# Two pre-normalized graph layers: distance-weighted aggregation, then symmetrically normalized convolution

A Trainium2 kernel in raw Bass, and a series of changes to it. Each change is traced through the code, then its result is given.

The kernel walks eight row blocks of `adj` as turns, each of eight column blocks taken in `ORDER`; the sync engine loads blocks into `raw`, the tensor engine transposes them into `turned_ps`, and the scalar engine copies them to `kept`. The vector engine cuts each block and, together with scalar logarithms and exponentials, forms the weights in `wt`, which the tensor engine multiplies with `msg` into `acc0` for the first layer. The second layer needs `support` of finished rows: `mix_once` uses columns already known, other blocks go to the DRAM tensor `spill` and come back through `late` for `mix_late` and the closing `END` jobs, and the sums are added into `mixed` or `mix_end`. Each engine runs its own instruction stream, and counted semaphores order reads, writes and buffer reuse, with `Turn.blocks` and `Turn.tally` computing many of the counts.

## The reference

~~~python
import numpy as np
import jax
import jax.numpy as jnp
def _softmax(x, axis=-1):
    return jax.nn.softmax(x, axis=axis)
def _gelu(x):
    return jax.nn.gelu(x, approximate=True)
def _silu(x):
    return jax.nn.silu(x)
def _sigmoid(x):
    return jax.nn.sigmoid(x)
def _layernorm(x, axis=-1, eps=1e-05):
    m = jnp.mean(x, axis=axis, keepdims=True)
    v = jnp.var(x, axis=axis, keepdims=True)
    return (x - m) / jnp.sqrt(v + eps)
def _scatter_add(tgt, idx, src, axis=0):
    return tgt.at[idx].add(src)
def _segment_sum(src, seg, n):
    return jax.ops.segment_sum(src, seg, n)
kernel_name = 'mk_adj_preln_d2_adj_r2_e70964'
def setup_inputs(seed: int=0):
    np.random.seed(seed)
    _w = jnp.asarray
    def _rec_inputs():
        import jax
        import jax.numpy as jnp
        _gk = jax.random.key(seed)
        x = -0.0005207 + 1.001 * jax.random.normal(jax.random.fold_in(_gk, 1), (4096, 128), jnp.float32)
        _a = jax.random.bernoulli(jax.random.fold_in(_gk, 2), 0.00195312, (4096, 4096))
        _a = jnp.logical_or(_a, jnp.swapaxes(_a, -1, -2))
        _a = jnp.logical_or(_a, jnp.eye(4096, dtype=bool))
        _af = _a.astype(jnp.float32)
        _af = _af * jax.random.uniform(jax.random.fold_in(_gk, 3), (4096, 4096), jnp.float32, 0.05, 2.05)
        adj = _af
        return (x, adj)
    x, adj = _rec_inputs()
    def _L0_gnn_setup():
        import jax, jax.numpy as jnp
        import numpy as np
        N = 4096
        D = 128
        CUTOFF = 1.0
        MU = 1.0
        SIGMA = 0.5
        def sensitivity(r, mu, sigma):
            return jnp.exp(-(1.0 / r - 1.0 / mu) ** 2 / (2.0 * sigma * sigma))
        key = jax.random.key(seed)
        k_z, k_d, k_w = jax.random.split(key, 3)
        z = jax.random.normal(k_z, (N, D), dtype=jnp.float32)
        dist_matrix = jax.random.uniform(k_d, (N, N), dtype=jnp.float32) * 2.0 + 0.05
        W = jax.random.normal(k_w, (D, D), dtype=jnp.float32)
        B = jnp.zeros((D,), dtype=jnp.float32)
        return {'z': z, 'dist_matrix': dist_matrix, 'W': W, 'B': B}
    _L0_gnn_all = _L0_gnn_setup()
    _L0_gnn_in = {k: v for k, v in _L0_gnn_all.items() if k in ('W', 'B')}
    del _L0_gnn_all
    def _L1_gnn_setup():
        import jax, jax.numpy as jnp
        import numpy as np
        N = 4096
        D_IN = 128
        D_OUT = 128
        key = jax.random.key(seed)
        k1, k2, k3 = jax.random.split(key, 3)
        x = jax.random.normal(k1, (N, D_IN), dtype=jnp.float32)
        adj = jax.random.uniform(k2, (N, N), dtype=jnp.float32)
        W = jax.random.normal(k3, (D_OUT, D_IN), dtype=jnp.float32) * (1.0 / np.sqrt(D_IN))
        return {'x': x, 'adj': adj, 'W': W}
    _L1_gnn_all = _L1_gnn_setup()
    _L1_gnn_in = {k: v for k, v in _L1_gnn_all.items() if k in ('W',)}
    del _L1_gnn_all
    return {'x': x, 'adj': adj, 'L0_gnn_W': _L0_gnn_in['W'], 'L0_gnn_B': _L0_gnn_in['B'], 'L1_gnn_W': _L1_gnn_in['W']}
def reference(x, adj, L0_gnn_W, L0_gnn_B, L1_gnn_W):
    import jax
    import jax.numpy as jnp
    def _L0_gnn_ref(z, dist_matrix, W, B):
        import jax, jax.numpy as jnp
        import numpy as np
        N = 4096
        D = 128
        CUTOFF = 1.0
        MU = 1.0
        SIGMA = 0.5
        def sensitivity(r, mu, sigma):
            return jnp.exp(-(1.0 / r - 1.0 / mu) ** 2 / (2.0 * sigma * sigma))
        msg = z @ W + B
        sens = sensitivity(dist_matrix, MU, SIGMA)
        weights = jnp.where(dist_matrix < CUTOFF, sens, 0.0)
        return weights @ msg
    def _L1_gnn_ref(x, adj, W):
        import jax, jax.numpy as jnp
        import numpy as np
        N = 4096
        D_IN = 128
        D_OUT = 128
        A_hat = adj + jnp.eye(adj.shape[0], dtype=adj.dtype)
        d_inv_sqrt = jnp.sum(A_hat, axis=1) ** (-0.5)
        A_norm = d_inv_sqrt[:, None] * A_hat * d_inv_sqrt[None, :]
        support = x @ W.T
        out = A_norm @ support
        return jax.nn.relu(out)
    h = jnp.maximum(_layernorm(x, axis=-1), 0.0)
    x = x + _L0_gnn_ref(h, adj, L0_gnn_W, L0_gnn_B)
    h = jnp.maximum(_layernorm(x, axis=-1), 0.0)
    x = x + _L1_gnn_ref(h, adj, L1_gnn_W)
    return x
_drawn_inputs = setup_inputs
def setup_inputs(seed=0):
    import zlib
    import numpy as np
    out = dict(_drawn_inputs(seed))
    spreads = {'L0_gnn_B': (0.0, 0.435)}
    factors = {}
    for name, (base, spread) in spreads.items():
        noise = np.random.default_rng([zlib.crc32(name.encode()), seed]).standard_normal(out[name].shape)
        drawn = base * np.exp(spread * noise) if base else spread * noise
        out[name] = jnp.asarray(drawn.astype(out[name].dtype))
    for name, factor in factors.items():
        out[name] = (out[name] * factor).astype(out[name].dtype)
    return out
~~~

## The kernel

This version passes the check below.

~~~python
from contextlib import ExitStack
import concourse.bass as bass
from concourse import mybir
P = 128
F32 = mybir.dt.float32
ALU = mybir.AluOpType
ACT = mybir.ActivationFunctionType
AX_X = mybir.AxisListType.X
EPS = 1e-5
CUTOFF = 1.0
LN_GUARD = 2.0 ** -30
G = 8
ORDER = [0, 1, 3, 4, 7, 2, 5, 6]
PHASES = [(0, 1, 0), (1, 2, 0), (3, 3, 3), (6, 2, 6)]
LATE = {
    0: [],
    3: [(3, 0, 0, True, False, 0), (4, 0, 1, False, False, 0), (5, 0, 2, False, True, 0)],
    6: [(1, 0, 3, True, False, 0), (2, 0, 4, False, True, 0), (3, 1, 3, True, False, 0), (4, 1, 4, False, True, 0),
        (5, 2, 3, True, False, 0), (5, 2, 4, False, True, 0), (6, 0, 5, True, True, 0), (7, 1, 5, True, True, 1),
        (7, 2, 5, True, True, 0)],
}
SHARE = {0: 0, 3: 1, 6: 3}
ADDS = {
    0: [],
    3: [(6, 0, 0), (7, "once", None)],
    6: [(3, 0, 0), (5, 1, 0), (6, 2, 0), (7, 0, 0), (G, "once", None), (G, 1, 1), (G, 2, 0)],
}
LATE_SLOTS = 3
RAW, KEPT, WTS = 4, 4, 4
AHEAD = 3
MUL_LAG = 3
def stored(known, slot=None):
    return [int(c >= known and slot in (None, p % KEPT)) for p, c in enumerate(ORDER)]
def at_once(known):
    return [int(c < known) for c in ORDER]
def per_step(items, known):
    return [sum(min(i[0], G - 1) == p for i in items[known]) for p in range(G)]
class Turn:
    def __init__(self, first, w, known):
        self.first, self.w, self.known = first, w, known
        self.row = first + w
    def blocks(self, p, per=1):
        return (self.first * G + p) * per + self.w * (G * per)
    def tally(self, events, p=0):
        before = sum(sum(events(k)) * n for f, n, k in PHASES if f < self.first)
        return before + self.w * sum(events(self.known)) + sum(events(self.known)[:p])
def build(nc, x, adj, w0, b0, w1, out):
    N, D = x.shape
    ROWS = N // G
    T = ROWS // P
    NT = N // P
    NB = G * G
    ctx = ExitStack()
    with ctx:
        def sb(name, shape):
            return ctx.enter_context(nc.sbuf_tensor(name, shape, F32))
        def ps(name, shape):
            return ctx.enter_context(nc.psum_tensor(name, shape, F32))
        def sem(name):
            return ctx.enter_context(nc.semaphore(name))
        spill = nc.dram_tensor("adj_t_spill", [G, G + 1, P, T, ROWS], F32, kind="Internal").ap()
        ident = sb("ident", [P, P])
        ones_row = sb("ones_row", [1, P])
        w0_sb = sb("w0_sb", [D, D])
        w1_sb = sb("w1_sb", [D, D])
        w1t = sb("w1t", [D, D])
        b_row = sb("b_row", [1, D])
        b_all = sb("b_all", [P, D])
        x1 = sb("x1", [P, NT, D])
        msg = sb("msg", [P, NT, D])
        support = sb("support", [P, NT, D])
        mixed = sb("mixed", [D, G, ROWS])
        raw = sb("raw", [P, RAW, T, ROWS])
        kept = sb("kept", [P, KEPT, T, ROWS])
        late = sb("late", [P, LATE_SLOTS, T, ROWS])
        wt = sb("wt", [P, WTS, T, ROWS])
        x1t = sb("x1t", [D, ROWS])
        x1_now = sb("x1_now", [P, T, D])
        hid = sb("hid", [P, T, D])
        hid_t = sb("hid_t", [D, ROWS])
        bn = sb("bn", [P, NT, 6])
        mv = sb("mv", [P, NT, 2])
        var0 = sb("var0", [P, NT])
        rs0 = sb("rs0", [P, NT])
        tmp0 = sb("tmp0", [P, NT])
        rowpart = sb("rowpart", [P, T, G])
        pows = sb("pows", [P, 2, T])
        inv = sb("inv", [P, 2, T])
        tmp1 = sb("tmp1", [P, 2, T])
        scale = sb("scale", [P, T])
        dinv = sb("dinv", [P, NT])
        mix_end = sb("mix_end", [D, 2, ROWS])
        fin = sb("fin", [P, 2, T, D])
        turned_ps = ps("turned_ps", [P, T, ROWS])
        acc0 = ps("acc0", [D, ROWS])
        acc_once = ps("acc_once", [D, ROWS])
        acc_late = ps("acc_late", [D, ROWS])
        side = ps("side", [P, ROWS])
        x_loaded = sem("x_loaded")
        w_loaded = sem("w_loaded")
        raw_loaded = [sem(f"raw_loaded{i}") for i in range(RAW)]
        spilled = [sem(f"spilled{i}") for i in range(KEPT)]
        late_loaded = [sem(f"late_loaded{i}") for i in range(LATE_SLOTS)]
        out_written = [sem(f"out_written{i}") for i in range(2)]
        ident_zeroed = sem("ident_zeroed")
        ident_done = sem("ident_done")
        turned = sem("turned")
        copied = sem("copied")
        summed = sem("summed")
        cut_done = sem("cut_done")
        ln_done = sem("ln_done")
        inv_done = sem("inv_done")
        quad_done = sem("quad_done")
        wt_done = sem("wt_done")
        acc0_done = sem("acc0_done")
        once_done = sem("once_done")
        late_done = sem("late_done")
        added = sem("added")
        x1_kept = sem("x1_kept")
        rows_summed = sem("rows_summed")
        x1t_copied = sem("x1t_copied")
        x1_turned = sem("x1_turned")
        x1_done = sem("x1_done")
        stats_done = sem("stats_done")
        moments_done = sem("moments_done")
        pows_done = sem("pows_done")
        pows_ln = sem("pows_ln")
        pows_exp = sem("pows_exp")
        newton = sem("newton")
        dinv_done = sem("dinv_done")
        scale_done = sem("scale_done")
        hid_done = sem("hid_done")
        hid_turned = sem("hid_turned")
        hid_t_done = sem("hid_t_done")
        sup_multiplied = sem("sup_multiplied")
        sup_done = sem("sup_done")
        small_mm = sem("small_mm")
        small_copied = sem("small_copied")
        bn_all = sem("bn_all")
        mv_all = sem("mv_all")
        var_all = sem("var_all")
        ln_all = sem("ln_all")
        exp_all = sem("exp_all")
        newton_all = sem("newton_all")
        h0_done = sem("h0_done")
        h0_turned = sem("h0_turned")
        h0_t_done = sem("h0_t_done")
        m_multiplied = sem("m_multiplied")
        msg_done = sem("msg_done")
        end_mixed = sem("end_mixed")
        end_added = sem("end_added")
        mix_turned = sem("mix_turned")
        out_summed = sem("out_summed")
        out_relu = sem("out_relu")
        out_done = sem("out_done")
        adj_blocks = adj.rearrange("(g a p) (c j) -> g c p a j", a=T, p=P, j=ROWS)
        x_rows = x.rearrange("(t p) d -> p t d", p=P)
        out_rows = out.rearrange("(g a p) d -> g p a d", a=T, p=P)
        NUM_ADDS = sum(n * len(ADDS[k]) for _, n, k in PHASES)
        NUM_LATE = sum(n * len(LATE[k]) for _, n, k in PHASES)
        LAST_KNOWN = PHASES[-1][2]
        END = [(r, c) for rows in (range(T), range(T, G)) for c in range(LAST_KNOWN, G) for r in rows]
        def turns(eng, turn, phases):
            for first, n, known in phases:
                if n == 1:
                    turn(Turn(first, 0, known))
                else:
                    with eng.Fori(0, n) as w:
                        turn(Turn(first, w, known))
        block = ctx.enter_context(nc.Block())
        @block.sync
        def _(sp):
            def load(t, p, n):
                if n >= RAW:
                    sp.wait_ge(cut_done, t.blocks(p - RAW + 1))
                sp.dma_start(raw[:, p % RAW], adj_blocks[t.row + p // G, ORDER[p % G]]).then_inc(raw_loaded[p % RAW], 16)
            def store(t, p):
                sp.wait_ge(copied, t.blocks(p + 1, 2))
                sp.dma_start(spill[t.row, 1 + ORDER[p]], kept[:, p % KEPT]).then_inc(spilled[p % KEPT], 16)
            def load_late(t, j):
                _, r, c, _, _, _ = LATE[t.known][j]
                jobs = t.tally(lambda k: per_step(LATE, k)) + j
                freed = jobs - LATE_SLOTS + 2 if j >= LATE_SLOTS else t.tally(lambda k: per_step(LATE, k)) + 1
                sp.wait_ge(late_done, freed)
                sp.dma_start(late[:, j % LATE_SLOTS], spill[t.w * SHARE[t.known] + r, 1 + c]).then_inc(late_loaded[j % LATE_SLOTS], 16)
            def wait_spilled(first):
                for slot in range(KEPT):
                    sp.wait_ge(spilled[slot], 16 * sum(n * sum(stored(k, slot)) for f, n, k in PHASES if f < first))
            def turn(t, last=False):
                jobs = LATE[t.known]
                for p in range(G):
                    if not (last and p + AHEAD >= G):
                        load(t, p + AHEAD, t.first * G + p + AHEAD)
                    if stored(t.known)[p]:
                        store(t, p)
                    for j, job in enumerate(jobs):
                        if job[0] == p + 1:
                            load_late(t, j)
            sp.dma_start(x1[:, 0:NT // 2], x_rows[:, 0:NT // 2]).then_inc(x_loaded, 16)
            sp.dma_start(x1[:, NT // 2:NT], x_rows[:, NT // 2:NT]).then_inc(x_loaded, 16)
            first = Turn(0, 0, 0)
            load(first, 0, 0)
            sp.dma_start(w0_sb[:], w0).then_inc(w_loaded, 16)
            sp.dma_start(w1_sb[:], w1).then_inc(w_loaded, 16)
            sp.dma_start(b_row[:], b0.rearrange("(a d) -> a d", a=1)).then_inc(w_loaded, 16)
            for n in range(1, AHEAD):
                load(first, n, n)
            for phase in PHASES[:-1]:
                wait_spilled(phase[0])
                turns(sp, turn, [phase])
            f, n, known = PHASES[-1]
            wait_spilled(f)
            turn(Turn(f, 0, known))
            turn(Turn(f, 1, known), last=True)
            wait_spilled(G)
            for j, (r, c) in enumerate(END):
                sp.wait_ge(late_done, NUM_LATE + j - LATE_SLOTS + 2)
                slot = (NUM_LATE + j) % LATE_SLOTS
                sp.dma_start(late[:, slot], spill[r, 1 + c]).then_inc(late_loaded[slot], 16)
            for r in range(G):
                sp.wait_ge(out_done, r + 1)
                sp.dma_start(out_rows[r], fin[:, r % 2]).then_inc(out_written[r % 2], 16)
            for b in range(2):
                sp.wait_ge(out_written[b], 16 * (G // 2))
        @block.gpsimd
        def _(pool):
            nc.gpsimd.memset(ident[:], 0.0).then_inc(ident_zeroed, 1)
            nc.gpsimd.memset(ones_row[:], 1.0).then_inc(x1_kept, 1)
            pool.wait_ge(ident_zeroed, 1)
            nc.gpsimd.affine_select(out=ident[:], in_=ident[:], compare_op=ALU.not_equal, fill=1.0, base=0,
                                    pattern=[[-1, P]], channel_multiplier=1).then_inc(ident_done, 1)
            nc.gpsimd.memset(mixed[:, 0:G // 2], 0.0).then_inc(once_done, 1)
            nc.gpsimd.memset(mixed[:, G // 2:G - 1], 0.0).then_inc(late_done, 1)
            nc.gpsimd.memset(mixed[:, G - 1:G], 0.0).then_inc(added, 1)
            with pool.Fori(0, G) as g:
                pool.wait_ge(x1_done, g + 1)
                nc.gpsimd.tensor_copy(x1[:, bass.ds(g * T, T), :], x1_now[:]).then_inc(x1_kept, 1)
        @block.tensor
        def _(pe):
            def turn_tile(t, p, q):
                n = t.first * G + p
                if q == 0:
                    pe.wait_ge(raw_loaded[p % RAW], (n // RAW + 1) * 16 + t.w * (16 * G // RAW))
                if q % 2 == 0 and n >= 1:
                    pe.wait_ge(copied, t.blocks(p - 1, 2) + q // 2 + 1)
                for a in range(T):
                    last = nc.tensor.transpose(turned_ps[:, q, a * P:(a + 1) * P],
                                               raw[:, p % RAW, a, q * P:(q + 1) * P], ident[:])
                if q % 2 == 1:
                    last.then_inc(turned, 1)
            def multiply_weights(t, p, tiles):
                c = ORDER[p % G]
                for q in tiles:
                    if q == 0:
                        pe.wait_ge(wt_done, t.blocks(p + 1))
                        if p == 0 and t.first >= 1:
                            pe.wait_ge(x1t_copied, t.row)
                    mm = nc.tensor.matmul(acc0[:], msg[:, c * T + q, :], wt[:, p % WTS, q, :],
                                          start=(p % G == 0 and q == 0), stop=(p % G == G - 1 and q == T - 1))
                    if q == T - 1:
                        mm.then_inc(acc0_done, 1)
            def mix_once(t, p):
                c, known = ORDER[p], at_once(t.known)
                begins, ends = sum(known[:p]) == 0, sum(known[p + 1:]) == 0
                pe.wait_ge(copied, t.blocks(p + 1, 2))
                if begins:
                    pe.wait_ge(added, t.tally(lambda k: per_step(ADDS, k)) + 1)
                if c == t.known - 1:
                    pe.wait_ge(sup_done, t.known)
                for q in range(T):
                    mm = nc.tensor.matmul(acc_once[:], support[:, c * T + q, :], kept[:, p % KEPT, q, :],
                                          start=(begins and q == 0), stop=(ends and q == T - 1))
                mm.then_inc(once_done, 1)
            def mix_late(t, j):
                _, r, c, begins, ends, bank = LATE[t.known][j]
                slot = j % LATE_SLOTS
                before = sum(n * len(LATE[k]) for f, n, k in PHASES if f < t.first) // LATE_SLOTS
                turn_loads = len(LATE[t.known]) // LATE_SLOTS
                pe.wait_ge(late_loaded[slot], (before + j // LATE_SLOTS + 1) * 16 + t.w * (16 * turn_loads))
                if c == t.known - 1:
                    pe.wait_ge(sup_done, t.known)
                if bank == 1:
                    pe.wait_ge(sup_done, t.row)
                if begins:
                    own = [i for i, a in enumerate(ADDS[t.known]) if a[2] == bank]
                    sums = [i for i, job in enumerate(LATE[t.known]) if job[3] and job[5] == bank]
                    k = sums.index(j)
                    pe.wait_ge(added, t.tally(lambda k: per_step(ADDS, k)) + 1 + (own[k - 1] + 1 if k else 0))
                acc = (acc_late, side)[bank]
                for q in range(T):
                    mm = nc.tensor.matmul(acc[:], support[:, c * T + q, :], late[:, slot, q, :],
                                          start=(begins and q == 0), stop=(ends and q == T - 1))
                mm.then_inc(late_done, 1)
            def turn_x1(g):
                pe.wait_ge(x1t_copied, g + 1)
                for a in range(T):
                    last = nc.tensor.transpose(side[:, a * P:(a + 1) * P], x1t[:, a * P:(a + 1) * P], ident[:])
                last.then_inc(x1_turned, 1)
            def turn_hid(g):
                pe.wait_ge(hid_done, g + 1)
                for a in range(T):
                    last = nc.tensor.transpose(side[:, a * P:(a + 1) * P], hid[:, a, :], ident[:])
                last.then_inc(hid_turned, 1)
            def multiply_support(g):
                pe.wait_ge(hid_t_done, g + 1)
                for a in range(T):
                    mm = nc.tensor.matmul(side[:, a * P:(a + 1) * P], hid_t[:, a * P:(a + 1) * P], w1t[:],
                                          start=True, stop=True)
                mm.then_inc(sup_multiplied, 1)
            def turn(t):
                for p in range(G):
                    n = t.first * G + p
                    for q in range(T):
                        turn_tile(t, p, q)
                    if t.first == 0:
                        turn_h0(p)
                        if n >= MUL_LAG:
                            multiply_weights(t, p - MUL_LAG, range(T))
                        multiply_msg(p)
                    if t.first >= 1 and p == 4:
                        turn_hid(t.row - 1)
                    if p >= 1 and at_once(t.known)[p - 1]:
                        mix_once(t, p - 1)
                    jobs = [j for j, job in enumerate(LATE[t.known]) if job[0] == p]
                    if jobs:
                        mix_late(t, jobs[0])
                    if t.first >= 1 and p == 3:
                        turn_x1(t.row - 1)
                    if t.first >= 1:
                        multiply_weights(t, p - MUL_LAG, range(T))
                    if t.first >= 1 and p == 4:
                        multiply_support(t.row - 1)
                    if jobs[1:]:
                        mix_late(t, jobs[1])
            pe.wait_ge(ident_done, 1)
            pe.wait_ge(x1_kept, 1)
            pe.wait_ge(w_loaded, 48)
            nc.tensor.matmul(acc_once[:, 0:D], ones_row[:], b_row[:], start=True, stop=True)
            nc.tensor.transpose(acc_late[:, 0:D], w1_sb[:], ident[:]).then_inc(small_mm, 1)
            pe.wait_ge(small_copied, 1)
            def turn_h0(p):
                c = ORDER[p]
                pe.wait_ge(h0_done, p + 1)
                for a in range(T):
                    last = nc.tensor.transpose(acc_once[:, a * P:(a + 1) * P], support[:, c * T + a, :], ident[:])
                last.then_inc(h0_turned, 1)
            def multiply_msg(p):
                pe.wait_ge(h0_t_done, p + 1)
                if p >= 1:
                    pe.wait_ge(msg_done, p)
                for a in range(T):
                    last = nc.tensor.matmul(acc_late[:, a * P:(a + 1) * P], hid_t[:, a * P:(a + 1) * P], w0_sb[:],
                                            start=True, stop=True)
                last.then_inc(m_multiplied, 1)
            turns(pe, turn, PHASES)
            def mix_end_block(j):
                r, c = END[j]
                i = NUM_LATE + j
                pe.wait_ge(late_loaded[i % LATE_SLOTS], (i // LATE_SLOTS + 1) * 16)
                if j == 0:
                    pe.wait_ge(copied, 2 * NB)
                if r >= T and c == LAST_KNOWN:
                    pe.wait_ge(end_added, r - T + 1)
                for q in range(T):
                    mm = nc.tensor.matmul(turned_ps[:, r % T, :], support[:, c * T + q, :],
                                          late[:, i % LATE_SLOTS, q, :],
                                          start=(c == LAST_KNOWN and q == 0), stop=(c == G - 1 and q == T - 1))
                mm.then_inc(late_done, 1)
            def turn_out(r):
                pe.wait_ge(end_added, r + 1)
                if r >= 2:
                    pe.wait_ge(out_summed, r - 1)
                bank = (acc_once, acc_late)[r % 2]
                for a in range(T):
                    last = nc.tensor.transpose(bank[:, a * P:(a + 1) * P], mix_end[:, r % 2, a * P:(a + 1) * P],
                                               ident[:])
                last.then_inc(mix_turned, 1)
            end = Turn(G, 0, G)
            for p in range(MUL_LAG):
                multiply_weights(end, p - MUL_LAG, range(T))
            outs = 0
            for j, (r, c) in enumerate(END):
                if j == T:
                    pe.wait_ge(sup_done, G)
                mix_end_block(j)
                if j == 0:
                    turn_x1(G - 1)
                if j == 1:
                    turn_hid(G - 1)
                if j == 2:
                    multiply_support(G - 1)
                if j >= T + 1 and outs < G and END[j - 1][1] == G - 1:
                    turn_out(END[j - 1][0])
                    outs += 1
            turn_out(G - 1)
        @block.scalar
        def _(act):
            def copy_half(t, p, half):
                n = t.first * G + p
                act.wait_ge(turned, t.blocks(p, 2) + half + 1)
                if half == 0 and n >= KEPT:
                    act.wait_ge(cut_done, t.blocks(p - KEPT + 1))
                    done = max(p - KEPT + 1, 0)
                    if t.known:
                        act.wait_ge(once_done, t.tally(at_once, done) + 1)
                    slot = p % KEPT
                    act.wait_ge(spilled[slot], t.tally(lambda k: stored(k, slot), done) * 16)
                q = half * 2
                nc.scalar.copy(kept[:, p % KEPT, q:q + 2, :], turned_ps[:, q:q + 2, :]).then_inc(copied, 1)
            def log(t, p):
                v = wt[:, p % WTS]
                act.wait_ge(cut_done, t.blocks(p + 1))
                nc.scalar.activation(v, v, ACT.Ln, bias=LN_GUARD).then_inc(ln_done, 1)
            def invert(t, p):
                v = wt[:, p % WTS]
                act.wait_ge(ln_done, t.blocks(p + 1))
                nc.scalar.activation(v, v, ACT.Exp, scale=-1.0).then_inc(inv_done, 1)
            def weigh(t, p):
                v = wt[:, p % WTS]
                act.wait_ge(quad_done, t.blocks(p + 1))
                nc.scalar.activation(v, v, ACT.Exp, scale=-2.0, bias=-2.0).then_inc(wt_done, 1)
            def end_rows(g):
                act.wait_ge(hid_turned, g + 1)
                nc.scalar.copy(hid_t[:], side[:]).then_inc(hid_t_done, 1)
                act.wait_ge(pows_done, g + 1)
                nc.scalar.activation(inv[:], pows[:], ACT.Ln).then_inc(pows_ln, 1)
                act.wait_ge(pows_ln, g + 1)
                nc.scalar.activation(inv[:], inv[:], ACT.Exp, scale=-0.5).then_inc(pows_exp, 1)
            def turn(t):
                for p in range(G):
                    n = t.first * G + p
                    copy_half(t, p, 0)
                    if t.first == 0:
                        act.wait_ge(h0_turned, p + 1)
                        if p >= 1:
                            act.wait_ge(m_multiplied, p)
                        nc.scalar.copy(hid_t[:], acc_once[:]).then_inc(h0_t_done, 1)
                    copy_half(t, p, 1)
                    if n >= 2:
                        weigh(t, p - 2)
                    if t.first >= 1 and p == 4:
                        end_rows(t.row - 1)
                    if n >= 1:
                        log(t, p - 1)
                        invert(t, p - 1)
            nc.scalar.preload_act_table_set("natural_log_exp_and_others")
            act.wait_ge(small_mm, 1)
            nc.scalar.copy(w1t[:], acc_late[:, 0:D])
            nc.scalar.copy(b_all[:], acc_once[:, 0:D]).then_inc(small_copied, 1)
            act.wait_ge(var_all, 1)
            nc.scalar.activation(rs0[:], var0[:], ACT.Ln).then_inc(ln_all, 1)
            act.wait_ge(ln_all, 1)
            nc.scalar.activation(rs0[:], rs0[:], ACT.Exp, scale=-0.5).then_inc(exp_all, 1)
            turns(act, turn, PHASES)
            end = Turn(G, 0, G)
            weigh(end, -2)
            log(end, -1)
            invert(end, -1)
            weigh(end, -1)
            end_rows(G - 1)
        @block.vector
        def _(dve):
            def row_sum(t, p):
                n = t.first * G + p
                dve.wait_ge(raw_loaded[p % RAW], (n // RAW + 1) * 16 + t.w * (16 * G // RAW))
                if p == 0 and t.first >= 1:
                    dve.wait_ge(rows_summed, t.row)
                nc.vector.tensor_reduce(rowpart[:, :, p:p + 1], raw[:, p % RAW], AX_X, ALU.add).then_inc(summed, 1)
                if p == G - 1:
                    dve.wait_ge(summed, t.blocks(p + 1))
                    if t.first >= 1:
                        dve.wait_ge(pows_ln, t.row)
                    nc.vector.tensor_reduce(pows[:, 0, :], rowpart[:], AX_X, ALU.add).then_inc(rows_summed, 1)
            def cut(t, p):
                v = kept[:, p % KEPT]
                dve.wait_ge(copied, t.blocks(p + 1, 2))
                if t.first * G + p >= WTS:
                    dve.wait_ge(acc0_done, t.blocks(p - WTS + 1))
                nc.vector.scalar_tensor_tensor(out=wt[:, p % WTS], in0=v, scalar=CUTOFF, in1=v, op0=ALU.is_lt,
                                               op1=ALU.mult).then_inc(cut_done, 1)
            def quad(t, p):
                v = wt[:, p % WTS]
                dve.wait_ge(inv_done, t.blocks(p + 1))
                nc.vector.scalar_tensor_tensor(out=v, in0=v, scalar=-2.0, in1=v, op0=ALU.add,
                                               op1=ALU.mult).then_inc(quad_done, 1)
            def add_sum(t, i):
                _, r, bank = ADDS[t.known][i]
                if r == "once":
                    dve.wait_ge(once_done, t.tally(at_once, G) + 1)
                    acc, row = acc_once, t.row
                else:
                    nth = sum(a[1] != "once" for a in ADDS[t.known][:i])
                    j = [j for j, job in enumerate(LATE[t.known]) if job[4]][nth]
                    dve.wait_ge(late_done, t.tally(lambda k: per_step(LATE, k)) + j + 2)
                    acc, row = (acc_late, side)[bank], t.w * SHARE[t.known] + r
                dve.wait_ge(added, t.tally(lambda k: per_step(ADDS, k)) + i + 1)
                rows = mixed[:, bass.ds(row, 1), :] if not isinstance(row, int) else mixed[:, row:row + 1, :]
                nc.vector.tensor_tensor(rows, acc[:].rearrange("d (a i) -> d a i", a=1), rows,
                                        ALU.add).then_inc(added, 1)
            def copy_x1t(g):
                dve.wait_ge(acc0_done, (g + 1) * G)
                nc.vector.tensor_copy(x1t[:], acc0[:]).then_inc(x1t_copied, 1)
            def end_rows(g):
                dve.wait_ge(x1_turned, g + 1)
                dve.wait_ge(x1_kept, g + 1)
                rows = x1[:, bass.ds(g * T, T), :]
                nc.vector.tensor_tensor(x1_now[:], side[:].rearrange("p (a d) -> p a d", a=T), rows,
                                        ALU.add).then_inc(x1_done, 1)
                dve.wait_ge(x1_done, g + 1)
                for a in range(T):
                    last = nc.vector.bn_stats(bn[:, a, :], x1_now[:, a, :])
                last.then_inc(stats_done, 1)
                dve.wait_ge(rows_summed, g + 1)
                dve.wait_ge(stats_done, g + 1)
                nc.vector.tensor_scalar(pows[:, 0, :], pows[:, 0, :], 1.0, None, ALU.add)
                for a in range(T):
                    last = nc.vector.bn_aggr(mv[:, a, :], bn[:, a, :])
                last.then_inc(moments_done, 1)
                dve.wait_ge(moments_done, g + 1)
                for a in range(T):
                    last = nc.vector.tensor_scalar(hid[:, a, :], x1_now[:, a, :], mv[:, a, 0:1], 0.0,
                                                   ALU.subtract, ALU.max)
                last.then_inc(hid_done, 1)
                nc.vector.tensor_scalar(pows[:, 1, :], mv[:, 0:T, 1], EPS, None, ALU.add).then_inc(pows_done, 1)
            def newton_step(y, a, tmp, done, before):
                nc.vector.tensor_tensor(tmp, y, y, ALU.mult).then_inc(done, 1)
                dve.wait_ge(done, before + 1)
                nc.vector.scalar_tensor_tensor(out=tmp, in0=tmp, scalar=-0.5, in1=a, op0=ALU.mult,
                                               op1=ALU.mult).then_inc(done, 1)
                dve.wait_ge(done, before + 2)
                nc.vector.scalar_tensor_tensor(out=y, in0=tmp, scalar=1.5, in1=y, op0=ALU.add,
                                               op1=ALU.mult).then_inc(done, 1)
                dve.wait_ge(done, before + 3)
            def make_support(g):
                dve.wait_ge(pows_exp, g + 1)
                newton_step(inv[:], pows[:], tmp1[:], newton, g * 3)
                nc.vector.tensor_copy(dinv[:, bass.ds(g * T, T)], inv[:, 0, :]).then_inc(dinv_done, 1)
                nc.vector.tensor_tensor(scale[:], inv[:, 0, :], inv[:, 1, :], ALU.mult).then_inc(scale_done, 1)
                dve.wait_ge(scale_done, g + 1)
                dve.wait_ge(sup_multiplied, g + 1)
                for a in range(T):
                    last = nc.vector.tensor_scalar(support[:, bass.ds(g * T + a, 1), :], side[:, a * P:(a + 1) * P],
                                                   scale[:, a:a + 1], None, ALU.mult)
                last.then_inc(sup_done, 1)
            def make_h0(p):
                for a in range(ORDER[p] * T, ORDER[p] * T + T):
                    last = nc.vector.tensor_scalar(support[:, a, :], x1[:, a, :], mv[:, a, 0:1], 0.0,
                                                   ALU.subtract, ALU.max)
                last.then_inc(h0_done, 1)
            def make_msg(p):
                dve.wait_ge(m_multiplied, p + 1)
                for a in range(T):
                    n = ORDER[p] * T + a
                    last = nc.vector.scalar_tensor_tensor(out=msg[:, n, :], in0=acc_late[:, a * P:(a + 1) * P],
                                                          scalar=rs0[:, n:n + 1], in1=b_all[:], op0=ALU.mult,
                                                          op1=ALU.add)
                last.then_inc(msg_done, 1)
            def turn(t):
                for p in range(G):
                    n = t.first * G + p
                    if t.first >= 1 and p == 3:
                        copy_x1t(t.row - 1)
                    if n >= 2:
                        quad(t, p - 2)
                    for i, a in enumerate(ADDS[t.known]):
                        if a[0] == p:
                            add_sum(t, i)
                    if t.first >= 1 and p == 3:
                        end_rows(t.row - 1)
                    if t.first == 0 and p + 1 < G:
                        make_h0(p + 1)
                    row_sum(t, p)
                    cut(t, p)
                    if t.first >= 1 and p == 4:
                        make_support(t.row - 1)
                    if t.first == 0:
                        make_msg(p)
                for i, a in enumerate(ADDS[t.known]):
                    if a[0] == G:
                        add_sum(t, i)
            for h in range(2):
                dve.wait_ge(x_loaded, 32)
                for a in range(h * NT // 2, (h + 1) * NT // 2):
                    last = nc.vector.bn_stats(bn[:, a, :], x1[:, a, :])
            last.then_inc(bn_all, 1)
            dve.wait_ge(bn_all, 1)
            for a in range(NT):
                last = nc.vector.bn_aggr(mv[:, a, :], bn[:, a, :])
            last.then_inc(mv_all, 1)
            dve.wait_ge(mv_all, 1)
            nc.vector.tensor_scalar(var0[:], mv[:, :, 1], EPS, None, ALU.add).then_inc(var_all, 1)
            make_h0(0)
            dve.wait_ge(exp_all, 1)
            newton_step(rs0[:], var0[:], tmp0[:], newton_all, 0)
            dve.wait_ge(small_copied, 1)
            turns(dve, turn, PHASES)
            end = Turn(G, 0, G)
            quad(end, -2)
            quad(end, -1)
            copy_x1t(G - 1)
            end_rows(G - 1)
            make_support(G - 1)
            def add_end(r):
                dve.wait_ge(late_done, NUM_LATE + 2 + END.index((r, G - 1)))
                dve.wait_ge(added, NUM_ADDS + 1)
                if r >= 2:
                    dve.wait_ge(mix_turned, r - 1)
                nc.vector.tensor_tensor(mix_end[:, r % 2, :], turned_ps[:, r % T, :], mixed[:, r, :],
                                        ALU.add).then_inc(end_added, 1)
            def finish(r):
                dve.wait_ge(mix_turned, r + 1)
                if r == 0:
                    dve.wait_ge(x1_kept, G + 1)
                    dve.wait_ge(sup_done, G)
                    dve.wait_ge(dinv_done, G)
                if r >= 2:
                    dve.wait_ge(out_written[r % 2], 16 * (r // 2))
                rows = slice(r * T, r * T + T)
                bank = (acc_once, acc_late)[r % 2]
                nc.vector.tensor_tensor(fin[:, r % 2], bank[:].rearrange("p (a d) -> p a d", a=T),
                                        support[:, rows, :], ALU.add).then_inc(out_summed, 1)
                dve.wait_ge(out_summed, r + 1)
                for a in range(T):
                    last = nc.vector.tensor_scalar(fin[:, r % 2, a, :], fin[:, r % 2, a, :],
                                                   dinv[:, r * T + a:r * T + a + 1], 0.0, ALU.mult, ALU.max)
                last.then_inc(out_relu, 1)
                dve.wait_ge(out_relu, r + 1)
                nc.vector.tensor_tensor(fin[:, r % 2], fin[:, r % 2], x1[:, rows, :], ALU.add).then_inc(out_done, 1)
            for r in range(G):
                add_end(r)
                if r >= 1:
                    finish(r - 1)
            finish(G - 1)
_INS = ["x", "adj", "L0_gnn_W", "L0_gnn_B", "L1_gnn_W"]
def kernel(**inputs):
    import numpy as _np
    import concourse.bacc as _bacc
    from concourse import mybir as _mybir
    from concourse.bass_utils import run_bass_kernel_spmd as _run
    nc = _bacc.Bacc("TRN2", target_bir_lowering=False, num_devices=1)
    arrays, args = {}, []
    for name in _INS:
        a = _np.ascontiguousarray(inputs[name])
        arrays[f"in_{name}_dram"] = a
        args.append(nc.dram_tensor(f"in_{name}_dram", a.shape, _mybir.dt.from_np(a.dtype), kind="ExternalInput").ap())
    shape = inputs["x"].shape
    args.append(nc.dram_tensor("out_0_dram", shape, _mybir.dt.float32, kind="ExternalOutput").ap())
    build(nc, *args)
    r = _run(nc, [arrays], core_ids=[0])
    return r.results[0]["out_0_dram"]
~~~

## The check

Each version is built for the chip and then run in the instruction-level simulator with its race detector on. The run must end, and the outputs must be finite and agree with the reference within bounds. A version can fail by a data race (a PSUM bank conflict among them), a semaphore race, a deadlock, NaN or inf, wrong values, a read of memory that it has not written, or a refusal by the build. The simulator fills memory that was never written with NaN and refuses most reads of bytes that still belong to an earlier tile.

## Change 1, to the kernel above

~~~diff
--- before.py
+++ after.py
@@ -312,26 +312,25 @@
                     n = t.first * G + p
                     for q in range(T):
                         turn_tile(t, p, q)
-                    if t.first == 0:
-                        turn_h0(p)
-                        if n >= MUL_LAG:
-                            multiply_weights(t, p - MUL_LAG, range(T))
-                        multiply_msg(p)
-                    if t.first >= 1 and p == 4:
-                        turn_hid(t.row - 1)
-                    if p >= 1 and at_once(t.known)[p - 1]:
-                        mix_once(t, p - 1)
-                    jobs = [j for j, job in enumerate(LATE[t.known]) if job[0] == p]
-                    if jobs:
-                        mix_late(t, jobs[0])
-                    if t.first >= 1 and p == 3:
-                        turn_x1(t.row - 1)
-                    if t.first >= 1:
-                        multiply_weights(t, p - MUL_LAG, range(T))
-                    if t.first >= 1 and p == 4:
-                        multiply_support(t.row - 1)
-                    if jobs[1:]:
-                        mix_late(t, jobs[1])
+                        if t.first == 0 and q == 0:
+                            turn_h0(p)
+                        if t.first == 0 and q == 2:
+                            multiply_msg(p)
+                        if q == 1 and p >= 1 and at_once(t.known)[p - 1]:
+                            mix_once(t, p - 1)
+                        if q >= 2:
+                            for k, j in enumerate(j for j, job in enumerate(LATE[t.known]) if job[0] == p):
+                                if k == q - 2:
+                                    mix_late(t, j)
+                        if n >= MUL_LAG and q in (0, 3):
+                            multiply_weights(t, p - MUL_LAG, (0, 1) if q == 0 else (2, 3))
+                        if t.first >= 1:
+                            if (p, q) == (3, 1):
+                                turn_x1(t.row - 1)
+                            if (p, q) == (4, 0):
+                                turn_hid(t.row - 1)
+                            if (p, q) == (4, 3):
+                                multiply_support(t.row - 1)
             pe.wait_ge(ident_done, 1)
             pe.wait_ge(x1_kept, 1)
             pe.wait_ge(w_loaded, 48)
@@ -562,14 +561,14 @@
                         copy_x1t(t.row - 1)
                     if n >= 2:
                         quad(t, p - 2)
-                    for i, a in enumerate(ADDS[t.known]):
-                        if a[0] == p:
-                            add_sum(t, i)
                     if t.first >= 1 and p == 3:
                         end_rows(t.row - 1)
                     if t.first == 0 and p + 1 < G:
                         make_h0(p + 1)
                     row_sum(t, p)
+                    for i, a in enumerate(ADDS[t.known]):
+                        if a[0] == p:
+                            add_sum(t, i)
                     cut(t, p)
                     if t.first >= 1 and p == 4:
                         make_support(t.row - 1)
~~~

The change spreads the tensor engine's side work between the `turn_tile` calls of each step, splits `multiply_weights` in two, and moves `add_sum` after `row_sum` and `end_rows`. Two things are to be checked: whether `multiply_msg` and `multiply_support` wait on `h0_t_done` and `hid_t_done` only after the `turned` increments the scalar engine needs, and whether `turn_x1` precedes any `mix_late` whose `added` count follows `end_rows`.

`multiply_msg(p)` now stands at `q == 2`; it waits on `h0_t_done` at `p + 1` and, from `p` of 1, on `msg_done` at `p`, which needs tensor work of earlier steps alone. The scalar engine gives `h0_t_done` after `copy_half(t, p, 0)`, which needs `turned` at 2p + 1, and after `h0_turned`. Tile 1 and `turn_h0` give these at `q` of 1 and 0, ahead of the wait. `multiply_support` stands at `(4, 3)` and waits `hid_t_done`; the scalar `end_rows` follows `copy_half(t, 4, 1)`, which needs tile 3's `turned`. `turn_tile` is the first call of that iteration, so the increment precedes the wait.

`turn_x1` is at `(3, 1)`. Job 2 of `LATE[6]`, at `(3, 2)`, begins a sum and waits for entry 0 of `ADDS[6]`, added in vector step 3 after `end_rows`. `end_rows` needs `x1_turned`, which is already on its way. `add_sum` also precedes `cut(t, p)`, the call that waits for both copied halves, so the adds awaited at `(3, 2)`, `(5, 2)` and `(6, 2)` need no tile 3 of their step.

The split `multiply_weights` keeps `acc0` alone in its bank, with `start` only at tile 0 of block 0.

Verdict: it passes the check.

Result: the version passed the check.

## Change 2, on top of change 1

~~~diff
--- before.py
+++ after.py
@@ -23,7 +23,7 @@
 ADDS = {
     0: [],
     3: [(6, 0, 0), (7, "once", None)],
-    6: [(3, 0, 0), (5, 1, 0), (6, 2, 0), (7, 0, 0), (G, "once", None), (G, 1, 1), (G, 2, 0)],
+    6: [(3, 0, 0), (5, 1, 0), (6, 2, 0), (7, 0, 0), (7, "once", None), (7, 1, 1), (7, 2, 0)],
 }
 LATE_SLOTS = 3
 RAW, KEPT, WTS = 4, 4, 4
@@ -34,7 +34,7 @@
 def at_once(known):
     return [int(c < known) for c in ORDER]
 def per_step(items, known):
-    return [sum(min(i[0], G - 1) == p for i in items[known]) for p in range(G)]
+    return [sum(i[0] == p for i in items[known]) for p in range(G)]
 class Turn:
     def __init__(self, first, w, known):
         self.first, self.w, self.known = first, w, known
@@ -318,9 +318,9 @@
                             multiply_msg(p)
                         if q == 1 and p >= 1 and at_once(t.known)[p - 1]:
                             mix_once(t, p - 1)
-                        if q >= 2:
-                            for k, j in enumerate(j for j, job in enumerate(LATE[t.known]) if job[0] == p):
-                                if k == q - 2:
+                        if q == 2:
+                            for j, job in enumerate(LATE[t.known]):
+                                if job[0] == p:
                                     mix_late(t, j)
                         if n >= MUL_LAG and q in (0, 3):
                             multiply_weights(t, p - MUL_LAG, (0, 1) if q == 0 else (2, 3))
@@ -329,7 +329,7 @@
                                 turn_x1(t.row - 1)
                             if (p, q) == (4, 0):
                                 turn_hid(t.row - 1)
-                            if (p, q) == (4, 3):
+                            if (p, q) == (4, 2):
                                 multiply_support(t.row - 1)
             pe.wait_ge(ident_done, 1)
             pe.wait_ge(x1_kept, 1)
@@ -566,17 +566,14 @@
                     if t.first == 0 and p + 1 < G:
                         make_h0(p + 1)
                     row_sum(t, p)
+                    if t.first >= 1 and p == 4:
+                        make_support(t.row - 1)
+                    cut(t, p)
+                    if t.first == 0:
+                        make_msg(p)
                     for i, a in enumerate(ADDS[t.known]):
                         if a[0] == p:
                             add_sum(t, i)
-                    cut(t, p)
-                    if t.first >= 1 and p == 4:
-                        make_support(t.row - 1)
-                    if t.first == 0:
-                        make_msg(p)
-                for i, a in enumerate(ADDS[t.known]):
-                    if a[0] == G:
-                        add_sum(t, i)
             for h in range(2):
                 dve.wait_ge(x_loaded, 32)
                 for a in range(h * NT // 2, (h + 1) * NT // 2):
~~~

The change moves end-of-turn adds into step 7, issues all `mix_late` jobs at `q == 2` and `multiply_support` at `(4, 2)`, and places `add_sum` after `cut`. Two things are to be checked: whether `hid_t_done` can arrive before the tensor engine turns tile 3 of step 4, and whether the `added` counts awaited by `mix_late` can arrive before tile 3 of that step.

In row block 1, step 4, `multiply_support(0)` now follows tile 2 and waits for `hid_t_done` at 1. The scalar engine gives that in `end_rows(0)`, placed after `copy_half(t, 4, 1)`, which waits for `turned` at 24 + 1 + 1 = 26. The tensor engine has given 16 in turn 0, 8 in steps 0 to 3, and 1 from tile 1: 25. The 26th belongs to tile 3, queued behind `multiply_support`. The Trainium skill, "TensorE: Matmul & The Clock Gate", says matmuls, transposes among them, start in program order; only weight loads are pulled ahead.

The circle is closed: the tensor engine waits for `hid_t_done`, the scalar engine for `turned`. The vector engine sits in `make_support(0)` on `pows_exp`, which the same `end_rows(0)` gives, and the sync engine's `store` waits for `copied` at 26 with 25 given.

The `added` counts hold a second fault. In row block 6, job 2 at `(3, 2)` waits for an add now behind `cut(t, 3)`, and `cut` needs the copy of tile 3. Row block 1 comes earlier, so the first circle stops the kernel.

Verdict: it deadlocks.

Result: the version deadlocked.

~~~text
DeadlockException: Deadlock detected!
simulate(): machine quiescent with 40 timeline(s) still parked — deadlock:
  core 0 I-1000: parked on DeviceAcquire { device: Engine { engine: PE, component: WAIT_STAGE }, role: OTHER, parts: DeviceParts { mask: 65535, mode: 0 } }
  core 0 I-1001: parked on DeviceAcquire { device: Engine { engine: PE, component: WAIT_STAGE }, role: OTHER, parts: DeviceParts { mask: 65535, mode: 0 } }
  core 0 I-1002: parked on DeviceAcquire { device: Engine { engine: PE, component: WAIT_STAGE }, role: OTHER, parts: DeviceParts { mask: 65535, mode: 0 } }
  core 0 I-1003: parked on DeviceAcquire { device: Engine { engine: PE, component: WAIT_STAGE }, role: OTHER, parts: DeviceParts { mask: 65535, mode: 0 } }
[cut]
~~~

## Change 3, on top of change 1

~~~diff
--- before.py
+++ after.py
@@ -216,7 +216,7 @@
             for j, (r, c) in enumerate(END):
                 sp.wait_ge(late_done, NUM_LATE + j - LATE_SLOTS + 2)
                 slot = (NUM_LATE + j) % LATE_SLOTS
-                sp.dma_start(late[:, slot], spill[r, 1 + c]).then_inc(late_loaded[slot], 16)
+                sp.dma_start(late[:, slot], spill[r, c]).then_inc(late_loaded[slot], 16)
             for r in range(G):
                 sp.wait_ge(out_done, r + 1)
                 sp.dma_start(out_rows[r], fin[:, r % 2]).then_inc(out_written[r % 2], 16)
~~~

The change makes the closing loads over `END` read `spill[r, c]` instead of `spill[r, 1 + c]` into `late`. Two things are to be checked: whether the index read holds the block that `store` wrote for column `c`, matching the `support` rows that `mix_end_block` multiplies, and whether every `spill` block read there has been written for its row under `stored(known)`.

`store` writes `spill[t.row, 1 + ORDER[p]]`, so column `c` lies at index `1 + c` and index 0 is never stored. `END` takes `c` of 6 and 7. The changed load reads indices 6 and 7, which are the places of columns 5 and 6. `mix_end_block` still multiplies by `support[:, c * T + q, :]`, the rows of columns 6 and 7. Block and `support` rows disagree for every `END` job.

`stored(known)` keeps only columns with `c >= known`. Row blocks 0 to 2 have `known` of 0 and 3 to 5 have 3, so their column 5 was written and the load brings finite but wrong data. Row blocks 6 and 7 have `known` of 6, so only columns 6 and 7 are stored, at indices 7 and 8.

`END` lists rows 0 to 3 for both columns, then rows 4 to 7, so entry 10 is `(6, 6)`. Its load reads `spill[6, 6]`, a whole block of `adj_t_spill` that no store touched. `wait_spilled(G)` counts only the stores that exist. Never-written memory is NaN in the simulator, and this load meets it before the mismatched sums can be compared.

Verdict: it produces NaN or inf.

Result: the version produced NaN or inf.

~~~text
NonfiniteError: adj_t_spill has 262144 nan elements, 100%
~~~
